# A change to a kernel

A Trainium2 kernel in raw Bass. Each change is traced through the code before it is run; then its result is given, and at the end why.

## The inputs

From the reference program:

~~~python
kernel_name = 'mk_rec_standalone_d1_rec_r8_4e9ec5'
~~~

The reference program's inputs, by name, type and shape:

~~~text
r_price: float32 [2048, 1]
r_user_id: int32 [2048, 1]
r_item_id: int32 [2048, 1]
r_age: int32 [2048, 1]
r_gender: int32 [2048, 1]
r_city: int32 [2048, 1]
r_category: int32 [2048, 1]
r_brand: int32 [2048, 1]
r_hour: int32 [2048, 1]
r_device: int32 [2048, 1]
L0_rec_emb_user: float32 [12500, 16]
L0_rec_emb_item: float32 [6250, 16]
L0_rec_emb_age: float32 [10, 8]
L0_rec_emb_gender: float32 [3, 4]
L0_rec_emb_city: float32 [100, 8]
L0_rec_emb_category: float32 [50, 8]
L0_rec_emb_brand: float32 [1000, 8]
L0_rec_emb_hour: float32 [24, 4]
L0_rec_emb_device: float32 [5, 4]
L0_rec_w_dense: float32 [19943]
L0_rec_b_dense: float32 []
L0_rec_fm_v: float32 [19943, 16]
L0_rec_W1: float32 [77, 256]
L0_rec_b1: float32 [256]
L0_rec_W2: float32 [256, 128]
L0_rec_b2: float32 [128]
L0_rec_W3: float32 [128, 64]
L0_rec_b3: float32 [64]
L0_rec_Wo: float32 [64, 1]
L0_rec_bo: float32 [1]
~~~

## The kernel

This version passes the check below. Parts that the changes do not touch are left out, as marked.

~~~python
import numpy as np
import concourse.bass as bass
from concourse import mybir
from contextlib import ExitStack
P = 128
BATCH = 2048
TILES = BATCH // P
NAMES = ["user", "item", "age", "gender", "city", "category", "brand", "hour", "device"]
VOCABS = [12500, 6250, 10, 3, 100, 50, 1000, 24, 5]
DIMS = [16, 16, 8, 4, 8, 8, 8, 4, 4]
E = 16
NFEAT = len(NAMES)
NF = sum(VOCABS) + 1
OFFSET = [sum(VOCABS[:i]) for i in range(NFEAT)]
REC = 2 * E + 1
BRAND = NAMES.index("brand")
SMALL = [f for f in range(2, NFEAT) if f != BRAND]
TINY = [NAMES.index("age"), NAMES.index("gender"), NAMES.index("device")]
TINY_ROWS = max(VOCABS[f] for f in TINY)
SLOT_FEATS = TINY + [f for f in SMALL if f not in TINY] + [BRAND]
SMALL_EMB = sum(DIMS[f] for f in SMALL)
SMALL_COLS = SMALL_EMB + E + 1
CHUNK_A = {NAMES.index("city"): 0, NAMES.index("hour"): VOCABS[NAMES.index("city")]}
TINY_AT = VOCABS[NAMES.index("category")]
CHUNK_B = {NAMES.index("category"): 0} | {f: TINY_AT + i * TINY_ROWS for i, f in enumerate(TINY)}
ROWS_A = sum(VOCABS[f] for f in CHUNK_A)
ROWS_B = TINY_AT + len(TINY) * TINY_ROWS
BRAND_DIM = DIMS[BRAND]
BRAND_COLS = BRAND_DIM + E + 1
BLOCK = 8
BLOCK_SHIFT = 3
TAB_COLS = 2 * SMALL_COLS + BLOCK * BRAND_COLS
# ... lines 33 to 36 left out
COL_SMALL = COL_ITEM + REC
COL_PRICE = COL_SMALL + SMALL_EMB
COL_BRAND = COL_PRICE + 1
COL_BRAND_MACH = COL_BRAND + BRAND_DIM
DEEP = COL_BRAND_MACH - COL_DEEP
Z_COLS = COL_BRAND_MACH + MACH
H1, H2, H3 = 256, 128, 64
PAIR = 2
# ... lines 45 to 52 stand in the diff
C_SLOTV = C_IOTA + BLOCK
C_SLOTV1 = C_SLOTV + 1
C_CMP = C_SLOTV1 + 1
C_COLS = C_CMP + 3
PB1 = C_COLS
PB2, PB3, PWO = PB1 + 2, PB1 + 3, PB1 + 4
# ... lines 59 to 68 stand in the diff
    NS = len(SLOT_FEATS)
    with ExitStack() as ctx:
        def sb(name, shape, dt=fp32):
            return ctx.enter_context(nc.sbuf_tensor(name, shape, dt))
        def ps(name, shape):
# ... lines 74 to 82 stand in the diff
        w_sb = sb("w_sb", [P, W_COLS])
        w1s = w_sb[0:DEEP, 0:H1]
        w2s = w_sb[:, H1:H1 + 2 * H2].rearrange("p (c n) -> p c n", c=2)
        w3s = w_sb[:, H1 + 2 * H2:W_COLS]
# ... lines 87 to 92 stand in the diff
        pos = sb("pos", [P, NFEAT, TILES])
        low_ok = sb("low_ok", [P, NFEAT, TILES])
        valid = sb("valid", [P, NFEAT, TILES])
        same = sb("same", [P, NFEAT - 1, NFEAT - 1, TILES])
        dup = sb("dup", [P, NFEAT - 1, TILES])
        kept = sb("kept", [P, TILES, 2])
        bneg = sb("bneg", [P, TILES])
        bsum = sb("bsum", [P, TILES])
        bclip = sb("bclip", [P, TILES], i32)
        blow = sb("blow", [P, TILES], i32)
        bmask = sb("bmask", [P, TILES, BLOCK])
        below = sb("below", [P, NFEAT - 2, TILES])
        above = sb("above", [P, NFEAT - 2, TILES])
# ... lines 106 to 117 stand in the diff
        rest = [sb(f"rest{k}", [P, TAB_COLS]) for k in range(2)]
        prs = sb("prs", [P, TILES])
        prsq = sb("prsq", [P, TILES])
        prq = sb("prq", [P, TILES])
        vlsq = sb("vlsq", [P, E])
        vlq = sb("vlq", [P, 1])
        bsc = sb("bsc", [P, 1])
        base = sb("base", [P, TILES, E + 1])
        Z = sb("Z", [P, TILES, Z_COLS])
        XT = sb("XT", [DEEP, BATCH])
        h1 = sb("h1", [P, 2, BATCH])
        h2 = sb("h2", [P, BATCH])
        h3 = sb("h3", [2 * H3, GROUPS, P])
        bprod = sb("bprod", [P, 2, PAIR, BLOCK, BRAND_COLS])
# ... lines 132 to 135 left out
        S = sb("S", [P, TILES, E + 1])
# ... lines 137 to 141 left out
        gidx = sb("gidx", [P, NFEAT], i32)
        grow = sb("grow", [P, NFEAT, REC])
        gw = sb("gw", [P, NFEAT, E + 1])
        gsq = sb("gsq", [P, NFEAT, E])
        gq = sb("gq", [P, 1])
        gsum = sb("gsum", [P, 1, E + 1])
        gsumsq = sb("gsumsq", [P, E])
        gs = sb("gs", [P, 1])
        psF = [ps(f"psF{i}", [P, 512]) for i in range(2)]
        psX = ps("psX", [P, 512])
# ... lines 152 to 159 stand in the diff
            return slice(STARTS[g] * P, (STARTS[g] + SIZES[g]) * P)
        def brand_ps(g):
            return psF[g % 2][:, 0:SIZES[g] * BLOCK * BRAND_COLS]
# ... lines 163 to 187 stand in the diff
        front_done = sem("front_done")
        brand_ready = sem("brand_ready")
        front_read = sem("front_read")
        small_read = sem("small_read")
        xt_done = sem("xt_done")
        xt_ready = sem("xt_ready")
        h1_done = sem("h1_done")
        h1a_ready = sem("h1a_ready")
        h1b_ready = sem("h1b_ready")
        h2_done = sem("h2_done")
        h2_ready = sem("h2_ready")
        h3_done = sem("h3_done")
        h3_ready = sem("h3_ready")
        deep_done = sem("deep_done")
        gidx_ready = sem("gidx_ready")
        grow_in = sem("grow_in")
        pool_turn = sem("pool_turn")
        gdve_done = sem("gdve_done")
# ... lines 206 to 228 stand in the diff
        @block.gpsimd
        def _(pool):
            nc.gpsimd.memset(ident[:, :], 0.0).then_inc(ident0, 1)
            nc.gpsimd.memset(ones[:, :], 1.0).then_inc(ones_ready, 1)
            pool.wait_ge(ident0, 1)
            nc.gpsimd.affine_select(out=ident[:, :], in_=ident[:, :], compare_op=ALU.not_equal, fill=1.0, base=0,
                                    pattern=[[-1, P]], channel_multiplier=1).then_inc(ident_ready, 1)
# ... lines 236 to 246 stand in the diff
            with pool.If(outside_found > 0):
                with pool.Fori(0, TILES) as t:
                    pool.wait_ge(gidx_ready, t + 1)
                    pool.sem_inc(pool_turn, 1)
                    for f in range(NFEAT):
                        pool.indirect_dma_start(
                            out=grow[:, f, :], out_offset=None, in_=user_rec,
                            in_offset=bass.IndirectOffsetOnAxis(ap=gidx[:, f:f + 1], axis=0),
                        ).then_inc(grow_in, 16)
# ... lines 256 to 273 stand in the diff
                               small_ps(g)[:, :, 0:SMALL_EMB]).then_inc(small_read, 1)
            def xt_copy(g):
                act.wait_ge(xt_done, g + 1)
                nc.scalar.copy(XT[:, tokens(g)], psX[0:DEEP, 0:SIZES[g] * P]).then_inc(xt_ready, 1)
            def h1_relu(g, c):
                act.wait_ge(h1_done, 2 * g + c + 1)
                nc.scalar.activation(h1[:, c, tokens(g)], psH1[c][:, 0:SIZES[g] * P], ACT.Relu,
                                     bias=par[:, PB1 + c:PB1 + c + 1]).then_inc((h1a_ready, h1b_ready)[c], 1)
            def h2_relu(g):
                act.wait_ge(h2_done, g + 1)
                nc.scalar.activation(h2[:, tokens(g)], psH2[:, 0:SIZES[g] * P], ACT.Relu,
                                     bias=par[:, PB2:PB2 + 1]).then_inc(h2_ready, 1)
            def h3_relu(g):
                act.wait_ge(h3_done, g + 1)
                n = SIZES[g] * H3
                nc.scalar.activation(h3[0:n, g, :], psH3[0:n, 0:P], ACT.Relu,
                                     bias=par[0:n, PB3:PB3 + 1]).then_inc(h3_ready, 1)
            small_embeddings(0)
            for g in range(GROUPS + 1):
                if g < GROUPS:
# ... lines 294 to 296 left out
                if g + 1 < GROUPS:
                    small_embeddings(g + 1)
                if g < GROUPS:
                    h1_relu(g, 0)
                    if g < GROUPS - 1:
# ... lines 302 to 305 left out
        def _(dve):
            done = [0]
            def mark(ins):
                ins.then_inc(dve_done, 1)
                done[0] += 1
                return done[0]
            def bt(ap, n):
                return ap.unsqueeze(2).to_broadcast([ap.shape[0], ap.shape[1], n])
# ... lines 314 to 341 stand in the diff
            sv = small_tab[:, :, SMALL_EMB:SMALL_EMB + E]
            bv = brand_tab[:, :, BRAND_DIM:BRAND_DIM + E]
            mark(nc.vector.tensor_tensor(tsq[:, 0:2, :], sv, sv, ALU.mult))
            m = mark(nc.vector.tensor_tensor(tsq[:, 2:2 + BLOCK, :], bv, bv, ALU.mult))
            dve.wait_ge(dve_done, m)
            m = mark(nc.vector.reduce_sum(tsum[:, :], tsq[:, :, :], AX))
            dve.wait_ge(dve_done, m)
            sl = small_tab[:, :, SMALL_COLS - 1]
            bl = brand_tab[:, :, BRAND_COLS - 1]
            mark(nc.vector.scalar_tensor_tensor(out=sl, in0=tsum[:, 0:2], scalar=-0.5, in1=sl,
# ... lines 352 to 376 stand in the diff
                m = mark(nc.vector.tensor_tensor(above[:, :, :], small_ids, bt(cst[:, C_VOC + 2:C_VOC + NFEAT], TILES),
                                                 ALU.is_ge))
                dve.wait_ge(dve_done, m)
                mark(nc.vector.tensor_tensor(pos[:, :, :], pq[:, :, :], wrap[:, :, :], ALU.add))
                m = mark(nc.vector.tensor_tensor(outside[:, :, :], below[:, :, :], above[:, :, :], ALU.max))
                dve.wait_ge(dve_done, m)
                nc.vector.reduce_max(anyout[:, :], outside[:, :, :].rearrange("p f t -> p (f t)"), AX)\
                    .then_inc(anyout_ready, 1)
                mark(nc.vector.tensor_scalar(low_ok[:, :, :], pos[:, :, :], 0.0, None, ALU.is_ge))
                def compare(f):
                    n = NFEAT - 1 - f
                    return mark(nc.vector.tensor_tensor(same[:, f, 0:n, :], pos[:, f + 1:NFEAT, :],
                                                        pos[:, f:f + 1, :].to_broadcast([P, n, TILES]), ALU.is_equal))
                return compare(0), compare(1)
            def weights_of_rows(m):
# ... lines 392 to 394 left out
                def weight(f):
                    return mark(nc.vector.scalar_tensor_tensor(out=kept[:, :, f], in0=dup[:, f, :], scalar=0.0,
                                                               in1=valid[:, f, :], op0=ALU.is_equal, op1=ALU.mult))
                dve.wait_ge(dve_done, m)
                mark(nc.vector.scalar_tensor_tensor(out=valid[:, :, :], in0=pos[:, :, :], scalar=float(NF - 2),
                                                    in1=low_ok[:, :, :], op0=ALU.is_le, op1=ALU.mult))
                duplicated(0)
                m = duplicated(1)
                dve.wait_ge(dve_done, m)
                weight(0)
                return weight(1)
            def price_terms():
                vl = lastb[:, 0:E]
                mark(nc.vector.tensor_scalar(prs[:, :], pr[:, :], 0.001, None, ALU.mult))
                mark(nc.vector.tensor_tensor(vlsq[:, :], vl, vl, ALU.mult))
                m = mark(nc.vector.tensor_tensor(bsc[:, :], lastb[:, E + 1:E + 2], lastb[:, E + 2:E + 3], ALU.add))
                dve.wait_ge(dve_done, m)
                mark(nc.vector.tensor_tensor(base[:, :, :], bt(prs[:, :], E + 1),
                                             lastb[:, 0:E + 1].unsqueeze(1).to_broadcast([P, TILES, E + 1]), ALU.mult))
                mark(nc.vector.tensor_tensor(prsq[:, :], prs[:, :], prs[:, :], ALU.mult))
                m = mark(nc.vector.reduce_sum(vlq[:, :], vlsq[:, :], AX))
                dve.wait_ge(dve_done, m)
                m = mark(nc.vector.tensor_scalar(prq[:, :], prsq[:, :], vlq[:, 0:1], -0.5, ALU.mult, ALU.mult))
# ... lines 418 to 434 stand in the diff
                dve.wait_ge(front_done, g + 1)
                prod = bprod[:, g % 2, 0:SIZES[g]]
                mark(nc.vector.tensor_tensor(
# ... lines 438 to 443 stand in the diff
                for t in range(SIZES[g]):
                    nc.vector.reduce_sum(Z[:, STARTS[g] + t, COL_BRAND:Z_COLS],
                                         prod[:, t].rearrange("p j c -> p c j"), AX).then_inc(brand_ready, 1)
            def h1b(g):
                dve.wait_ge(h1_done, 2 * g + 2)
                nc.vector.tensor_scalar(h1[:, 1, tokens(g)], psH1[1][:, 0:SIZES[g] * P], par[:, PB1 + 1:PB1 + 2],
                                        0.0, ALU.add, ALU.max).then_inc(h1b_ready, 1)
            def machine(groups):
                ts = slice(STARTS[groups[0]], STARTS[groups[-1]] + SIZES[groups[-1]])
                for g in groups:
                    dve.wait_ge(rows_in[g], SIZES[g] * 2 * 16)
                w = wrows[:, ts].rearrange("p t f c -> p (t f) c")
                pair = Z[:, ts, 0:2 * COL_ITEM_MACH].rearrange("p t (f c) -> p t f c", f=2)[:, :, :, 0:MACH]
                m = mark(nc.vector.tensor_tensor(
                    wrows[:, ts], pair, kept[:, ts, :].unsqueeze(3).to_broadcast([P, ts.stop - ts.start, 2, MACH]), ALU.mult))
                dve.wait_ge(dve_done, m)
                mark(nc.vector.tensor_tensor(rsq[:, ts].rearrange("p t f c -> p (t f) c"), w[:, :, 0:E], w[:, :, 0:E],
                                             ALU.mult))
                m = mark(nc.vector.tensor_tensor(S[:, ts, :], wrows[:, ts, 0, :], wrows[:, ts, 1, :], ALU.add))
                dve.wait_ge(dve_done, m)
                mark(nc.vector.reduce_sum(rq[:, ts], rsq[:, ts].rearrange("p t f c -> p t (f c)"), AX))
                m = mark(nc.vector.tensor_tensor(S[:, ts, :], S[:, ts, :], front[:, ts, :], ALU.add))
                dve.wait_ge(dve_done, m)
                m = mark(nc.vector.tensor_tensor(S[:, ts, :], S[:, ts, :], Z[:, ts, COL_BRAND_MACH:Z_COLS], ALU.add))
                dve.wait_ge(dve_done, m)
                m = mark(nc.vector.tensor_tensor(ssq[:, ts, :], S[:, ts, 0:E], S[:, ts, 0:E], ALU.mult))
                dve.wait_ge(dve_done, m)
                m = mark(nc.vector.reduce_sum(sq[:, ts], ssq[:, ts, :], AX))
                dve.wait_ge(dve_done, m)
                m = mark(nc.vector.tensor_tensor(sq[:, ts], sq[:, ts], rq[:, ts], ALU.subtract))
# ... lines 474 to 484 stand in the diff
            dve.wait_ge(dve_done, m)
# ... lines 486 to 497 stand in the diff
                if g in MACHINE_AFTER:
                    m = machine(MACHINE_AFTER[g])
            dve.wait_ge(dve_done, m)
            with dve.If(outside_found > 0):
                step = [0]
                def link(ins):
                    step[0] += 1
                    ins.then_inc(gdve_done, 1)
                    dve.wait_ge(gdve_done, step[0])
                for f in range(NFEAT - 1):
                    n = NFEAT - 1 - f
                    link(nc.vector.tensor_tensor(same[:, f, 0:n, :], pos[:, f + 1:NFEAT, :],
                                                 pos[:, f:f + 1, :].to_broadcast([P, n, TILES]), ALU.is_equal))
                    link(nc.vector.reduce_max(dup[:, f, :], same[:, f, 0:n, :].rearrange("p g t -> p t g"), AX))
                    link(nc.vector.scalar_tensor_tensor(out=gkept[:, :, f], in0=dup[:, f, :], scalar=0.0,
                                                        in1=valid[:, f, :], op0=ALU.is_equal, op1=ALU.mult))
                link(nc.vector.tensor_copy(gkept[:, :, NFEAT - 1], valid[:, NFEAT - 1, :]))
                before, steps = step[0], 10
                with dve.Fori(0, TILES) as t:
                    at = [before]
                    def chain(ins):
# ... lines 519 to 525 stand in the diff
                        gw[:, :, :], grow[:, :, 0:E + 1],
                        gkept[:, bass.ds(t, 1), :].rearrange("p a f -> p (a f)").unsqueeze(2)
                        .to_broadcast([P, NFEAT, E + 1]), ALU.mult))
                    chain(nc.vector.tensor_tensor(gsq[:, :, :], gw[:, :, 0:E], gw[:, :, 0:E], ALU.mult))
                    chain(nc.vector.reduce_sum(gq[:, :], gsq[:, :, :].rearrange("p f c -> p (f c)"), AX))
                    chain(nc.vector.reduce_sum(gsum[:, 0, :], gw[:, :, :].rearrange("p f c -> p c f"), AX))
                    chain(nc.vector.tensor_tensor(gsum[:, :, :], gsum[:, :, :], base[:, bass.ds(t, 1), :], ALU.add))
                    chain(nc.vector.tensor_tensor(gsumsq[:, :], gsum[:, 0, 0:E], gsum[:, 0, 0:E], ALU.mult))
                    chain(nc.vector.reduce_sum(gs[:, :], gsumsq[:, :], AX))
                    chain(nc.vector.tensor_tensor(gs[:, :], gs[:, :], gq[:, :], ALU.subtract))
                    chain(nc.vector.scalar_tensor_tensor(out=fm[:, bass.ds(t, 1)], in0=gs[:, :], scalar=0.5,
                                                         in1=gsum[:, 0, E:E + 1], op0=ALU.mult, op1=ALU.add))
                    assert at[0] - before == steps
            dve.wait_ge(deep_done, GROUPS)
# ... lines 540 to 566 stand in the diff
            def transposes(g):
                pe.wait_ge(brand_ready, STARTS[g] + SIZES[g])
                pe.wait_ge(small_read, g + 1)
                pe.wait_ge(rows_in[g], SIZES[g] * 2 * 16)
                if g >= 1:
                    pe.wait_ge(xt_ready, g)
                for t in range(SIZES[g]):
                    last = nc.tensor.transpose(psX[0:DEEP, t * P:(t + 1) * P],
                                               Z[:, STARTS[g] + t, COL_DEEP:COL_BRAND_MACH], ident[:, :])
                last.then_inc(xt_done, 1)
            def layer1(g):
# ... lines 578 to 581 left out
                for c in range(2):
                    nc.tensor.matmul(psH1[c][:, 0:SIZES[g] * P], w1s[:, c * P:(c + 1) * P], XT[:, tokens(g)],
                                     start=True, stop=True).then_inc(h1_done, 1)
            def layer2(g):
                if g >= 1:
                    pe.wait_ge(h2_ready, g)
                n = SIZES[g] * P
                pe.wait_ge(h1a_ready, g + 1)
                nc.tensor.matmul(psH2[:, 0:n], w2s[:, 0, :], h1[:, 0, tokens(g)], start=True, stop=False)
                pe.wait_ge(h1b_ready, g + 1)
                nc.tensor.matmul(psH2[:, 0:n], w2s[:, 1, :], h1[:, 1, tokens(g)], start=False, stop=True)\
                    .then_inc(h2_done, 1)
            def layer3(g):
                if g >= 1:
                    pe.wait_ge(h3_ready, g)
                pe.wait_ge(h2_ready, g + 1)
                for i in range(SIZES[g]):
                    t = STARTS[g] + i
                    last = nc.tensor.matmul(psH3[i * H3:(i + 1) * H3, 0:P], w3s[:, :], h2[:, t * P:(t + 1) * P],
# ... lines 601 to 613 stand in the diff
            pe.wait_ge(w_in, 16)
            pe.wait_ge(facts_in, 16)
# ... lines 616 to 622 stand in the diff
                if g >= 2 and g != GROUPS - 1:
# ... lines 624 to 657 stand in the diff
    c[:, C_CMP + 2] = np.arange(P)
    return c
def lay_out(inputs):
    x = {k: np.asarray(v) for k, v in inputs.items()}
    ids = np.stack([x[f"r_{n}_id"] if f"r_{n}_id" in x else x[f"r_{n}"] for n in NAMES])[:, :, 0]
    by_tile = ids.reshape(NFEAT, P, TILES)
# ... lines 664 to 673 stand in the diff
    for k, feats in enumerate((CHUNK_A, CHUNK_B)):
        c0 = k * SMALL_COLS
        for f, at in feats.items():
            rows = slice(at, at + VOCABS[f])
            here = slice(OFFSET[f], OFFSET[f] + VOCABS[f])
            tables[rows, c0 + emb_at[f]:c0 + emb_at[f] + DIMS[f]] = emb[f]
            tables[rows, c0 + SMALL_EMB:c0 + SMALL_EMB + E] = fm_v[here]
            tables[rows, c0 + SMALL_COLS - 1:c0 + SMALL_COLS] = w_dense[here]
    here = slice(OFFSET[BRAND], OFFSET[BRAND] + VOCABS[BRAND])
    brand = np.concatenate([emb[BRAND], fm_v[here], w_dense[here]], 1)
    tables[0:VOCABS[BRAND] // BLOCK, 2 * SMALL_COLS:] = brand.reshape(VOCABS[BRAND] // BLOCK, BLOCK * BRAND_COLS)
    w1_at = [sum(DIMS[:f]) for f in range(NFEAT + 1)]
    order = [0, 1] + SMALL + [NFEAT] + [BRAND]
    w1 = [x["L0_rec_W1"][w1_at[f]:w1_at[f] + (DIMS + [1])[f]] for f in order]
    w1 = np.concatenate(w1[:2] + [np.zeros((MACH, H1), np.float32)] + w1[2:])
    weights = np.zeros((P, W_COLS), np.float32)
    weights[0:DEEP, 0:H1] = w1
    weights[:, H1:H1 + 2 * H2] = x["L0_rec_W2"].reshape(2, P, H2).transpose(1, 0, 2).reshape(P, -1)
    weights[:, H1 + 2 * H2:] = x["L0_rec_W3"]
    facts = np.zeros((P, FACTS), np.float32)
    facts[:, 0:C_COLS] = constants()
    facts[:, PB1:PB1 + 2] = x["L0_rec_b1"].reshape(2, P).T
    facts[:, PB2] = x["L0_rec_b2"]
    for i in range(2):
        facts[i * H3:(i + 1) * H3, PB3] = x["L0_rec_b3"]
# ... lines 699 to 708 stand in the diff
        "item_rec": records(1, ("embedding", "machine")),
        "tables": tables,
        "weights": weights,
    }
def kernel(**inputs):
    import concourse.bacc as _bacc
    from concourse.bass_utils import run_bass_kernel_spmd as _run
    nc = _bacc.Bacc("TRN2", target_bir_lowering=False, num_devices=1)
# ... lines 717 to 720 left out
~~~

## The check

Each version is built for the chip and then run in the instruction-level simulator with its race detector on. The run must end, and the outputs must be finite and agree with the reference within bounds. A version can fail by a data race, a semaphore race, a deadlock, NaN or inf, wrong values, a read of memory that it has not written, or a refusal by the build. The simulator fills memory that was never written with NaN and refuses most reads of bytes that still belong to an earlier tile. The race detector takes semaphore waits and drains, with what follows from them, as order. Queue order serves between TensorE's matmuls and transposes, except in the row-tile case below; on another engine it does not order a compute instruction's write after an earlier compute instruction's read, whatever the distance. It also counts as data races, when nothing orders them, two engines on one PSUM bank and 32-partition quadrant, reads included; two matmuls from different row tiles of one tiling mode into one bank and quadrant; and two Pool instructions in which different Q7 cores both read or both write the same 16 partitions, the cores being counted from each operand's start partition. A wait on an engine's compute instruction covers its earlier compute instructions. Most reads of SBUF or PSUM bytes last written under another tensor's name are refused, padding included.

## Change 1, to the kernel above

~~~diff
--- before.py
+++ after.py
@@ -45,8 +45,10 @@
 SIZES = [PAIR] * (TILES // PAIR - 1) + [1] * PAIR
 STARTS = [sum(SIZES[:g]) for g in range(len(SIZES))]
 GROUPS = len(SIZES)
+FLAG_GROUP = 4
 MACHINE_AFTER = {1: (0, 1), 3: (2, 3), 5: (4, 5), 7: (6,), 8: (7, 8)}
-HOT_AT = [0, 2, 6, 10, TILES]
+QUADS = 4
+QUAD = P // QUADS
 C_OFF = 0
 C_VOC = C_OFF + NFEAT
 C_IOTA = C_VOC + NFEAT
@@ -59,10 +61,15 @@
 P_PRICE = PWO + 2
 P_LAST = P_PRICE + TILES
 FACTS = P_LAST + E + 3
-INTS = NFEAT * TILES + P
+S_SHIFT = PAIR * P
+S_COLS = S_SHIFT + 1
+CHUNKS = 3
+SPARE = 4
 W_COLS = H1 + 2 * H2 + H3
-def rec_kernel(nc, ints, facts, user_rec, item_rec, tables, weights, scratch, out):
-    fp32, bf16, i32, u8 = mybir.dt.float32, mybir.dt.bfloat16, mybir.dt.int32, mybir.dt.uint8
+ID_SHIFT = NF + OFFSET[1]
+RECS = 2 * NF + OFFSET[1]
+def rec_kernel(nc, row_ids, slots, spread, ints, facts, user_rec, item_rec, tables, weights, out):
+    fp32, bf16, fp16, i32 = mybir.dt.float32, mybir.dt.bfloat16, mybir.dt.float16, mybir.dt.int32
     ALU = mybir.AluOpType
     ACT = mybir.ActivationFunctionType
     AX = mybir.AxisListType.X
@@ -74,9 +81,11 @@
             return ctx.enter_context(nc.psum_tensor(name, shape, fp32))
         def sem(name):
             return ctx.enter_context(nc.semaphore(name))
-        ints_sb = sb("ints_sb", [P, INTS], i32)
-        ids = ints_sb[:, 0:NFEAT * TILES].rearrange("p (f t) -> p f t", f=NFEAT)
-        slot_ids = ints_sb[0:NS * TILES, NFEAT * TILES:INTS]
+        rid_sb = sb("rid_sb", [P, 2, TILES], i32)
+        slot_sb = sb("slot_sb", [P, S_COLS], i32)
+        slot_ids = slot_sb[:, 0:S_SHIFT]
+        emap = sb("emap", [P, PAIR, CHUNKS, P], fp16)
+        ids = sb("ids", [P, NFEAT, TILES], i32)
         cst = par = sb("facts_sb", [P, FACTS])
         pr = cst[:, P_PRICE:P_LAST]
         lastb = cst[:, P_LAST:FACTS]
@@ -87,6 +96,8 @@
         tab = sb("tab", [P, TAB_COLS])
         ident = sb("ident", [P, P])
         ones = sb("ones", [P, 1])
+        rq2 = sb("rq2", [P, 2, TILES])
+        ridx = sb("ridx", [P, 2, TILES], i32)
         pq = sb("pq", [P, NFEAT, TILES])
         idx = sb("idx", [P, NFEAT, TILES], i32)
         wrap = sb("wrap", [P, NFEAT, TILES])
@@ -106,12 +117,12 @@
         outside = sb("outside", [P, NFEAT - 2, TILES])
         anyout = sb("anyout", [P, 1])
         flag = sb("flag", [1, 1], i32)
-        sneg = sb("sneg", [NS * TILES, P])
-        ssum = sb("ssum", [NS * TILES, P])
-        sclip = sb("sclip", [NS * TILES, P], i32)
-        s8 = sb("s8", [NS * TILES, P], u8)
-        idrow = [sb(f"idrow{c}", [P, BATCH], u8) for c in range(3)]
-        hot = [sb(f"hot{c}", [P, BATCH], bf16) for c in range(3)]
+        sneg = sb("sneg", [P, PAIR * P])
+        ssum = sb("ssum", [P, PAIR * P])
+        sclip = sb("sclip", [P, PAIR * P], i32)
+        shigh = sb("shigh", [P, PAIR * P], i32)
+        s16 = sb("s16", [P, PAIR * P], fp16)
+        hot = sb("hot", [P, TILES, CHUNKS, P], bf16)
         tsq = sb("tsq", [P, 2 + BLOCK, E])
         tsum = sb("tsum", [P, 2 + BLOCK])
         part = [sb(f"part{k}", [P, TAB_COLS], bf16) for k in range(3)]
@@ -152,8 +163,12 @@
         psH1 = [ps(f"psH1{c}", [P, 512]) for c in range(2)]
         psH2 = ps("psH2", [P, 512])
         psH3 = ps("psH3", [P, 512])
-        psY = ps("psY", [P, 512])
-        psFlag = psY[0:1, 511:512]
+        psY = psH3[:, P:P + TILES]
+        psFlag = psF[FLAG_GROUP % 2][0:1, 511:512]
+        psId = ps("psId", [P, 512])
+        def ids_ps(t):
+            bank = (psId, psH1[0], psH1[1], psH2)[t] if t < SPARE else psId
+            return bank[:, 0:CHUNKS * P].rearrange("p (c n) -> p c n", c=CHUNKS)
         def tiles(g):
             return slice(STARTS[g], STARTS[g] + SIZES[g])
         def tokens(g):
@@ -163,25 +178,26 @@
         def small_ps(g):
             o = PAIR * BLOCK * BRAND_COLS
             return psF[g % 2][:, o:o + SIZES[g] * SMALL_COLS].rearrange("p (t c) -> p t c", t=SIZES[g])
+        rid_in = sem("rid_in")
+        slot_in = sem("slot_in")
+        emap_in = sem("emap_in")
         ints_in = sem("ints_in")
         facts_in = sem("facts_in")
         tab_in = sem("tab_in")
         w_in = sem("w_in")
         dve_done = sem("dve_done")
         idx_ready = sem("idx_ready")
-        s8_ready = sem("s8_ready")
-        scratch_ready = sem("scratch_ready")
-        idrow_in = [sem(f"idrow_in{c}") for c in range(3)]
+        shigh_ready = sem("shigh_ready")
+        s16_ready = sem("s16_ready")
+        spread_done = sem("spread_done")
         hot_ready = sem("hot_ready")
         tab_summed = sem("tab_summed")
         part_ready = sem("part_ready")
         rest_ready = sem("rest_ready")
-        tab_ready = sem("tab_ready")
         ident0 = sem("ident0")
         ident_ready = sem("ident_ready")
         ones_ready = sem("ones_ready")
         anyout_ready = sem("anyout_ready")
-        flag_sum = sem("flag_sum")
         flag_ready = sem("flag_ready")
         zprice_ready = sem("zprice_ready")
         rows_in = [sem(f"rows_in{g}") for g in range(GROUPS)]
@@ -206,23 +222,12 @@
         y_ready = sem("y_ready")
         out_done = sem("out_done")
         block = ctx.enter_context(nc.Block())
-        def spread(eng, chunk, at, n, f):
-            s = SLOT_FEATS.index(f)
-            eng.dma_start(idrow[chunk][at:at + n, :], scratch[s:s + 1, :].to_broadcast([n, BATCH]))\
-               .then_inc(idrow_in[chunk], 16)
         @block.sync
         def _(sp):
-            sp.dma_start(ints_sb[:, :], ints).then_inc(ints_in, 16)
-            sp.dma_start(tab[:, :], tables).then_inc(tab_in, 16)
-            sp.wait_ge(s8_ready, 1)
-            sp.dma_start(scratch.rearrange("f (t p) -> (f t) p", p=P), s8[:, :]).then_inc(scratch_ready, 16)
-            sp.wait_ge(scratch_ready, 16)
-            spread(sp, 2, 0, P, BRAND)
-            category = NAMES.index("category")
-            spread(sp, 1, 0, VOCABS[category], category)
-            sp.dma_start(idrow[1][TINY_AT:ROWS_B, :],
-                         scratch[0:len(TINY), :].unsqueeze(1).to_broadcast([len(TINY), TINY_ROWS, BATCH]))\
-              .then_inc(idrow_in[1], 16)
+            sp.dma_start(rid_sb[:, :, :], row_ids).then_inc(rid_in, 16)
+            sp.dma_start(slot_sb[:, :], slots).then_inc(slot_in, 16)
+            sp.dma_start(emap[:, :, :, :], spread).then_inc(emap_in, 16)
+            sp.dma_start(ids[:, :, :], ints).then_inc(ints_in, 16)
             sp.wait_ge(y_ready, 1)
             sp.dma_start(out.rearrange("(p t) -> p t", t=TILES), y[:, :]).then_inc(out_done, 16)
             sp.wait_ge(out_done, 16)
@@ -236,11 +241,11 @@
             for g in range(GROUPS):
                 for t in range(STARTS[g], STARTS[g] + SIZES[g]):
                     for f, table, at in ((0, user_rec, 0), (1, item_rec, COL_ITEM)):
-                        if t == 0:
-                            pool.wait_ge(idx_ready, f + 1)
+                        if t == 0 and f == 0:
+                            pool.wait_ge(idx_ready, 1)
                         pool.indirect_dma_start(
                             out=Z[:, t, at:at + REC], out_offset=None, in_=table,
-                            in_offset=bass.IndirectOffsetOnAxis(ap=idx[:, f, t:t + 1], axis=0),
+                            in_offset=bass.IndirectOffsetOnAxis(ap=ridx[:, f, t:t + 1], axis=0),
                         ).then_inc(rows_in[g], 16)
             pool.wait_ge(flag_ready, 1)
             outside_found = pool.value_load(flag[0:1, 0:1])
@@ -256,18 +261,18 @@
         @block.scalar
         def _(act):
             act.dma_start(cst[:, :], facts).then_inc(facts_in, 16)
+            act.dma_start(tab[:, :], tables).then_inc(tab_in, 16)
             act.dma_start(w_sb[:, :], weights).then_inc(w_in, 16)
             act.wait_ge(facts_in, 16)
             nc.scalar.copy(Z[:, :, COL_PRICE], pr[:, :]).then_inc(zprice_ready, 1)
+            act.wait_ge(shigh_ready, 1)
+            nc.scalar.copy(s16[:, :], shigh[:, :]).then_inc(s16_ready, 1)
             act.wait_ge(tab_summed, 1)
             nc.scalar.copy(part[0][:, :], tab[:, :]).then_inc(part_ready, 1)
-            act.wait_ge(scratch_ready, 16)
-            for f, at in CHUNK_A.items():
-                spread(act, 0, at, VOCABS[f], f)
             act.wait_ge(rest_ready, 1)
             nc.scalar.copy(part[1][:, :], rest[0][:, :]).then_inc(part_ready, 1)
             act.wait_ge(rest_ready, 2)
-            nc.scalar.copy(part[2][:, :], rest[1][:, :]).then_inc(tab_ready, 1)
+            nc.scalar.copy(part[2][:, :], rest[1][:, :]).then_inc(part_ready, 1)
             def small_embeddings(g):
                 act.wait_ge(front_read, g + 1)
                 nc.scalar.copy(Z[:, tiles(g), COL_SMALL:COL_PRICE],
@@ -314,28 +319,23 @@
             def remainder(k, src):
                 dve.wait_ge(part_ready, k + 1)
                 nc.vector.tensor_tensor(rest[k][:, :], src[:, :], part[k][:, :], ALU.subtract).then_inc(rest_ready, 1)
-            dve.wait_ge(ints_in, 16)
-            for f in range(2):
-                m = mark(nc.vector.tensor_scalar(pq[:, f, :], ids[:, f, :], float(OFFSET[f] + NF), 0.0, ALU.add, ALU.max))
-            for f in range(2):
-                dve.wait_ge(dve_done, m - 1 + f)
-                nc.vector.tensor_scalar(idx[:, f, :], pq[:, f, :], float(2 * NF - 1), None, ALU.min)\
-                    .then_inc(idx_ready, 1)
-            nslot = NS * TILES
+            dve.wait_ge(rid_in, 16)
+            m = mark(nc.vector.tensor_scalar(rq2[:, :, :], rid_sb[:, :, :], float(ID_SHIFT), 0.0, ALU.add, ALU.max))
+            dve.wait_ge(dve_done, m)
+            nc.vector.tensor_scalar(ridx[:, :, :], rq2[:, :, :], float(RECS - 1), None, ALU.min).then_inc(idx_ready, 1)
+            dve.wait_ge(slot_in, 16)
             dve.wait_ge(facts_in, 16)
-            m = mark(nc.vector.tensor_scalar(sneg[:, :], slot_ids[:, :], 0.0, cst[0:nslot, C_SLOTV:C_SLOTV + 1],
+            m = mark(nc.vector.tensor_scalar(sneg[:, :], slot_ids, 0.0, cst[:, C_SLOTV:C_SLOTV + 1],
                                              ALU.is_lt, ALU.mult))
             dve.wait_ge(dve_done, m)
-            m = mark(nc.vector.tensor_tensor(ssum[:, :], sneg[:, :], slot_ids[:, :], ALU.add))
+            m = mark(nc.vector.tensor_tensor(ssum[:, :], sneg[:, :], slot_ids, ALU.add))
             dve.wait_ge(dve_done, m)
-            m = mark(nc.vector.tensor_scalar(sclip[:, :], ssum[:, :], 0.0, cst[0:nslot, C_SLOTV1:C_SLOTV1 + 1],
+            m = mark(nc.vector.tensor_scalar(sclip[:, :], ssum[:, :], 0.0, cst[:, C_SLOTV1:C_SLOTV1 + 1],
                                              ALU.max, ALU.min))
             dve.wait_ge(dve_done, m)
-            b0 = (NS - 1) * TILES
-            m = mark(nc.vector.tensor_scalar(sclip[b0:nslot, :], sclip[b0:nslot, :], BLOCK_SHIFT, None,
-                                             ALU.arith_shift_right))
-            dve.wait_ge(dve_done, m)
-            nc.vector.tensor_copy(s8[:, :], sclip[:, :]).then_inc(s8_ready, 1)
+            nc.vector.tensor_tensor(shigh[:, :], sclip[:, :],
+                                    slot_sb[:, S_SHIFT:S_COLS].to_broadcast([P, PAIR * P]),
+                                    ALU.arith_shift_right).then_inc(shigh_ready, 1)
             dve.wait_ge(tab_in, 16)
             small_tab = tab[:, 0:2 * SMALL_COLS].rearrange("p (a c) -> p a c", a=2)
             brand_tab = tab[:, 2 * SMALL_COLS:TAB_COLS].rearrange("p (a c) -> p a c", a=BLOCK)
@@ -352,25 +352,24 @@
                                                 op0=ALU.mult, op1=ALU.add))
             nc.vector.scalar_tensor_tensor(out=bl, in0=tsum[:, 2:2 + BLOCK], scalar=-0.5, in1=bl,
                                            op0=ALU.mult, op1=ALU.add).then_inc(tab_summed, 1)
-            bid = ids[:, BRAND, :]
-            m = mark(nc.vector.tensor_scalar(bneg[:, :], bid, 0.0, float(VOCABS[BRAND]), ALU.is_lt, ALU.mult))
-            dve.wait_ge(dve_done, m)
-            m = mark(nc.vector.tensor_tensor(bsum[:, :], bneg[:, :], bid, ALU.add))
-            dve.wait_ge(dve_done, m)
-            m = mark(nc.vector.tensor_scalar(bclip[:, :], bsum[:, :], 0.0, float(VOCABS[BRAND] - 1), ALU.max, ALU.min))
-            dve.wait_ge(dve_done, m)
-            m = mark(nc.vector.tensor_scalar(blow[:, :], bclip[:, :], BLOCK - 1, None, ALU.bitwise_and))
-            dve.wait_ge(dve_done, m)
-            remainder(0, tab)
-            mask_m = mark(nc.vector.tensor_tensor(
-                bmask[:, :, :], bt(blow[:, :], BLOCK),
-                cst[:, C_IOTA:C_IOTA + BLOCK].unsqueeze(1).to_broadcast([P, TILES, BLOCK]), ALU.is_equal))
-            remainder(1, rest[0])
+            def brand_masks():
+                dve.wait_ge(ints_in, 16)
+                bid = ids[:, BRAND, :]
+                m = mark(nc.vector.tensor_scalar(bneg[:, :], bid, 0.0, float(VOCABS[BRAND]), ALU.is_lt, ALU.mult))
+                dve.wait_ge(dve_done, m)
+                m = mark(nc.vector.tensor_tensor(bsum[:, :], bneg[:, :], bid, ALU.add))
+                dve.wait_ge(dve_done, m)
+                m = mark(nc.vector.tensor_scalar(bclip[:, :], bsum[:, :], 0.0, float(VOCABS[BRAND] - 1), ALU.max, ALU.min))
+                dve.wait_ge(dve_done, m)
+                m = mark(nc.vector.tensor_scalar(blow[:, :], bclip[:, :], BLOCK - 1, None, ALU.bitwise_and))
+                dve.wait_ge(dve_done, m)
+                return mark(nc.vector.tensor_tensor(
+                    bmask[:, :, :], bt(blow[:, :], BLOCK),
+                    cst[:, C_IOTA:C_IOTA + BLOCK].unsqueeze(1).to_broadcast([P, TILES, BLOCK]), ALU.is_equal))
             def weights_of_features():
-                m = mark(nc.vector.tensor_tensor(pq[:, :, :], ids, bt(cst[:, C_OFF:C_OFF + NFEAT], TILES), ALU.add))
-                dve.wait_ge(dve_done, m)
-                nc.vector.tensor_scalar(idx[:, 2:NFEAT, :], pq[:, 2:NFEAT, :], 0.0, float(2 * NF - 1),
-                                        ALU.max, ALU.min).then_inc(idx_ready, 1)
+                m = mark(nc.vector.tensor_tensor(pq[:, :, :], ids[:, :, :], bt(cst[:, C_OFF:C_OFF + NFEAT], TILES), ALU.add))
+                dve.wait_ge(dve_done, m)
+                mark(nc.vector.tensor_scalar(idx[:, :, :], pq[:, :, :], 0.0, float(2 * NF - 1), ALU.max, ALU.min))
                 mark(nc.vector.tensor_scalar(wrap[:, :, :], pq[:, :, :], float(NF), float(-NF), ALU.is_ge, ALU.mult))
                 small_ids = ids[:, 2:NFEAT, :]
                 mark(nc.vector.tensor_scalar(below[:, :, :], small_ids, 0.0, None, ALU.is_lt))
@@ -418,17 +417,12 @@
                 dve.wait_ge(dve_done, m)
                 return mark(nc.vector.scalar_tensor_tensor(out=base[:, :, E], in0=prq[:, :], scalar=bsc[:, 0:1],
                                                              in1=base[:, :, E], op0=ALU.add, op1=ALU.add))
-            def one_hot(b):
-                cols = slice(HOT_AT[b] * P, HOT_AT[b + 1] * P)
-                for c, n, loads in ((2, P, 1), (0, ROWS_A, 2), (1, ROWS_B, 2)):
-                    if b == 0:
-                        dve.wait_ge(idrow_in[c], 16 * loads)
-                    nc.vector.tensor_tensor(hot[c][0:n, cols], idrow[c][0:n, cols],
-                                            cst[0:n, C_CMP + c:C_CMP + c + 1]
-                                            .to_broadcast([n, cols.stop - cols.start]), ALU.is_equal)\
-                        .then_inc(hot_ready, 1)
+            def one_hot(t):
+                dve.wait_ge(spread_done, t + 1)
+                nc.vector.tensor_tensor(hot[:, t], ids_ps(t),
+                                        cst[:, C_CMP:C_CMP + CHUNKS].unsqueeze(2).to_broadcast([P, CHUNKS, P]),
+                                        ALU.is_equal).then_inc(hot_ready, 1)
             def flag_copy():
-                dve.wait_ge(flag_sum, 1)
                 nc.vector.tensor_copy(flag[:, :], psFlag).then_inc(flag_ready, 1)
             def brand_block(g):
                 ts = tiles(g)
@@ -438,6 +432,8 @@
                     prod.rearrange("p t j c -> p (t j) c"), brand_ps(g).rearrange("p (a c) -> p a c", c=BRAND_COLS),
                     bt(bmask[:, ts, :].rearrange("p t j -> p (t j)"), BRAND_COLS), ALU.mult))
                 m = done[0]
+                if g == FLAG_GROUP:
+                    flag_copy()
                 nc.vector.tensor_tensor(front[:, ts, :], small_ps(g)[:, :, SMALL_EMB:SMALL_COLS], base[:, ts, :],
                                         ALU.add).then_inc(front_read, 1)
                 dve.wait_ge(dve_done, m)
@@ -474,11 +470,17 @@
                 dve.wait_ge(dve_done, m)
                 return mark(nc.vector.scalar_tensor_tensor(out=fm[:, ts], in0=sq[:, ts], scalar=0.5,
                                                            in1=S[:, ts, E], op0=ALU.mult, op1=ALU.add))
-            m = price_terms()
+            remainder(0, tab)
             one_hot(0)
             one_hot(1)
-            dve.wait_ge(dve_done, m)
+            remainder(1, rest[0])
+            one_hot(2)
+            one_hot(3)
+            mask_m = brand_masks()
+            m = price_terms()
+            dve.wait_ge(dve_done, max(m, mask_m))
             brand_block(0)
+            one_hot(4)
             brand_block(1)
             _, compared = weights_of_features()
             m = weights_of_rows(compared)
@@ -486,12 +488,12 @@
             for g in range(GROUPS):
                 if g == GROUPS - 1:
                     h1b(g)
-                if g == 0:
-                    flag_copy()
+                if 2 * g + 5 < TILES:
+                    one_hot(2 * g + 5)
                 if g + 2 < GROUPS:
                     brand_block(g + 2)
-                if g < 2:
-                    one_hot(g + 2)
+                if 2 * g + 6 < TILES:
+                    one_hot(2 * g + 6)
                 if g == GROUPS - 1:
                     dve.wait_ge(flag_ready, 1)
                     outside_found = dve.value_load(flag[0:1, 0:1])
@@ -519,7 +521,8 @@
                         at[0] += 1
                         ins.then_inc(gdve_done, 1)
                         dve.wait_ge(gdve_done, t * steps + at[0])
-                    chain(nc.vector.tensor_copy(gidx[:, :], idx[:, :, bass.ds(t, 1)].rearrange("p f a -> p (f a)")))
+                    chain(nc.vector.tensor_scalar(gidx[:, :], idx[:, :, bass.ds(t, 1)].rearrange("p f a -> p (f a)"),
+                                                  float(ID_SHIFT - NF), None, ALU.add))
                     dve.sem_inc(gidx_ready, 1)
                     dve.wait_ge(grow_in, (t + 1) * (NFEAT * 16))
                     chain(nc.vector.tensor_tensor(
@@ -540,27 +543,36 @@
             nc.vector.tensor_tensor(y[:, :], psY[:, 0:TILES], fm[:, :], ALU.add).then_inc(y_ready, 1)
         @block.tensor
         def _(pe):
+            def spread_ids(t):
+                q, h, i = t // (PAIR * PAIR), t // PAIR % PAIR, t % PAIR
+                rows = slice(q * QUAD, q * QUAD + PAIR * NS)
+                if t >= SPARE:
+                    pe.wait_ge(hot_ready, t)
+                for c in range(CHUNKS):
+                    last = nc.tensor.matmul(ids_ps(t)[:, c, :], emap[rows, h, c, :], s16[rows, i * P:(i + 1) * P],
+                                            start=True, stop=True)
+                last.then_inc(spread_done, 1)
             def lookups(g):
-                if g == 0:
-                    pe.wait_ge(tab_ready, 1)
                 if g >= 2:
                     pe.wait_ge(small_read, g - 1)
-                before = 3 * sum(a <= STARTS[g] for a in HOT_AT[1:])
-                pe.wait_ge(hot_ready, before + 1)
+                if g == FLAG_GROUP:
+                    pe.wait_ge(ones_ready, 1)
+                    pe.wait_ge(anyout_ready, 1)
+                    nc.tensor.matmul(psFlag, anyout[:, :], ones[:, :], start=True, stop=True)
+                pe.wait_ge(hot_ready, STARTS[g] + SIZES[g])
                 width = BLOCK * BRAND_COLS
-                def token_tile(t):
-                    return slice((STARTS[g] + t) * P, (STARTS[g] + t + 1) * P)
                 for t in range(SIZES[g]):
                     for k in range(3):
-                        nc.tensor.matmul(brand_ps(g)[:, t * width:(t + 1) * width], hot[2][:, token_tile(t)],
+                        if g == 0 and t == 0:
+                            pe.wait_ge(part_ready, k + 1)
+                        nc.tensor.matmul(brand_ps(g)[:, t * width:(t + 1) * width], hot[:, STARTS[g] + t, 2, :],
                                          part[k][:, 2 * SMALL_COLS:TAB_COLS], start=(k == 0), stop=(k == 2))
-                pe.wait_ge(hot_ready, before + 3)
                 for t in range(SIZES[g]):
                     for k in range(3):
-                        nc.tensor.matmul(small_ps(g)[:, t, :], hot[0][0:ROWS_A, token_tile(t)],
+                        nc.tensor.matmul(small_ps(g)[:, t, :], hot[0:ROWS_A, STARTS[g] + t, 0, :],
                                          part[k][0:ROWS_A, 0:SMALL_COLS], start=(k == 0), stop=False)
                     for k in range(3):
-                        last = nc.tensor.matmul(small_ps(g)[:, t, :], hot[1][0:ROWS_B, token_tile(t)],
+                        last = nc.tensor.matmul(small_ps(g)[:, t, :], hot[0:ROWS_B, STARTS[g] + t, 1, :],
                                                 part[k][0:ROWS_B, SMALL_COLS:2 * SMALL_COLS],
                                                 start=False, stop=(k == 2))
                 last.then_inc(front_done, 1)
@@ -601,13 +613,16 @@
                                             start=True, stop=True)
                 last.then_inc(h3_done, 1)
             def layer4(g):
-                if g == 0:
-                    pe.wait_ge(flag_ready, 1)
                 pe.wait_ge(h3_ready, g + 1)
                 n = SIZES[g]
                 nc.tensor.matmul(psY[:, tiles(g)], h3[0:n * H3, g, :], par[0:n * H3, PWO:PWO + n],
                                  start=True, stop=True).then_inc(deep_done, 1)
+            pe.wait_ge(emap_in, 16)
+            pe.wait_ge(s16_ready, 1)
+            for t in range(SPARE):
+                spread_ids(t)
             lookups(0)
+            spread_ids(4)
             lookups(1)
             pe.wait_ge(ident_ready, 1)
             pe.wait_ge(zprice_ready, 1)
@@ -616,7 +631,10 @@
             for g in range(GROUPS + 2):
                 if g < GROUPS:
                     transposes(g)
+                if 2 * g + 5 < TILES:
+                    spread_ids(2 * g + 5)
                 if g == 0:
+                    spread_ids(6)
                     lookups(2)
                 if 1 <= g <= GROUPS:
                     layer2(g - 1)
@@ -624,34 +642,44 @@
                     layer4(g - 2)
                 if g < GROUPS:
                     layer1(g)
-                if g == 0:
-                    pe.wait_ge(ones_ready, 1)
-                    pe.wait_ge(anyout_ready, 1)
-                    nc.tensor.matmul(psFlag, anyout[:, :], ones[:, :], start=True, stop=True).then_inc(flag_sum, 1)
                 if 1 <= g <= GROUPS:
                     layer3(g - 1)
                 if g == GROUPS - 1:
                     layer4(g - 2)
                 if 1 <= g < GROUPS - 2:
+                    if 2 * g + 6 < TILES:
+                        spread_ids(2 * g + 6)
                     lookups(g + 2)
 def build(nc, arrays):
     args = {name: nc.dram_tensor(name, a.shape, mybir.dt.from_np(a.dtype), kind="ExternalInput").ap()
             for name, a in arrays.items()}
-    scratch = nc.dram_tensor("slot_rows", (len(SLOT_FEATS), BATCH), mybir.dt.uint8, kind="Internal").ap()
     out = nc.dram_tensor("out", (BATCH,), mybir.dt.float32, kind="ExternalOutput").ap()
-    rec_kernel(nc, scratch=scratch, out=out, **args)
+    rec_kernel(nc, out=out, **args)
 def edge(table, before, after):
     return np.concatenate([np.repeat(table[:1], before, 0), table, np.repeat(table[-1:], after, 0)])
+def slot_rows():
+    n = len(SLOT_FEATS)
+    return [(q, h, s, q * QUAD + h * n + s) for q in range(QUADS) for h in range(PAIR) for s in range(n)]
+def spread_map():
+    m = np.zeros((P, PAIR, CHUNKS, P), np.float16)
+    for q, h, s, row in slot_rows():
+        f = SLOT_FEATS[s]
+        for k, feats in enumerate((CHUNK_A, CHUNK_B)):
+            if f in feats:
+                m[row, h, k, feats[f]:feats[f] + (TINY_ROWS if f in TINY else VOCABS[f])] = 1
+        if f == BRAND:
+            m[row, h, 2, :] = 1
+    return m
 def constants():
     c = np.zeros((P, C_COLS), np.float32)
     for f in range(NFEAT):
         c[:, C_OFF + f] = OFFSET[f] + NF
         c[:, C_VOC + f] = VOCABS[f]
     c[:, C_IOTA:C_IOTA + BLOCK] = np.arange(BLOCK)
-    for s, f in enumerate(SLOT_FEATS):
-        c[s * TILES:(s + 1) * TILES, C_SLOTV] = VOCABS[f]
-        c[s * TILES:(s + 1) * TILES, C_SLOTV1] = VOCABS[f] - 1
-    c[0:ROWS_B, C_CMP + 1] = -1
+    for q, h, s, row in slot_rows():
+        c[row, C_SLOTV] = VOCABS[SLOT_FEATS[s]]
+        c[row, C_SLOTV1] = VOCABS[SLOT_FEATS[s]] - 1
+    c[:, C_CMP:C_CMP + 2] = -1
     for k, feats in enumerate((CHUNK_A, CHUNK_B)):
         for f, at in feats.items():
             c[at:at + VOCABS[f], C_CMP + k] = np.arange(VOCABS[f])
@@ -664,10 +692,11 @@
     emb = [x[f"L0_rec_emb_{n}"] for n in NAMES]
     fm_v, w_dense = x["L0_rec_fm_v"], x["L0_rec_w_dense"][:, None]
     def records(f, order):
-        v, o = VOCABS[f], OFFSET[f]
-        rows = np.concatenate([edge(emb[f], NF + o - v, 0), edge(emb[f], 0, NF - o - v)])
+        v, before = VOCABS[f], ID_SHIFT - NF - OFFSET[f]
+        rows = np.concatenate([edge(emb[f], ID_SHIFT - v, 0), edge(emb[f], 0, RECS - ID_SHIFT - v)])
         machine = np.concatenate([fm_v, w_dense], 1)
-        parts = {"machine": np.concatenate([machine, machine]), "embedding": rows}
+        machine = edge(np.concatenate([machine, machine]), before, OFFSET[1] - before)
+        parts = {"machine": machine, "embedding": rows}
         return np.concatenate([parts[name] for name in order], 1)
     tables = np.zeros((P, TAB_COLS), np.float32)
     emb_at = {f: sum(DIMS[g] for g in SMALL[:i]) for i, f in enumerate(SMALL)}
@@ -699,10 +728,16 @@
         facts[i * H3:(i + 1) * H3, PWO + i] = x["L0_rec_Wo"][:, 0]
     facts[:, P_PRICE:P_LAST] = x["r_price"].reshape(P, TILES)
     facts[:, P_LAST:] = np.concatenate([fm_v[-1], w_dense[-1], x["L0_rec_b_dense"].reshape(1), x["L0_rec_bo"]])
-    ints = np.zeros((P, INTS), np.int32)
-    ints[:, 0:NFEAT * TILES] = by_tile.transpose(1, 0, 2).reshape(P, -1)
-    ints[0:len(SLOT_FEATS) * TILES, NFEAT * TILES:] = by_tile[SLOT_FEATS].transpose(0, 2, 1).reshape(-1, P)
+    ints = np.ascontiguousarray(by_tile.transpose(1, 0, 2), dtype=np.int32)
+    slots = np.zeros((P, S_COLS), np.int32)
+    for q, h, s, row in slot_rows():
+        first = (q * PAIR + h) * PAIR
+        slots[row, 0:S_SHIFT] = by_tile[SLOT_FEATS[s], :, first:first + PAIR].T.reshape(-1)
+        slots[row, S_SHIFT] = BLOCK_SHIFT if SLOT_FEATS[s] == BRAND else 0
     return {
+        "row_ids": np.ascontiguousarray(ints[:, 0:2]),
+        "slots": slots,
+        "spread": spread_map(),
         "ints": ints,
         "facts": facts,
         "user_rec": records(0, ("machine", "embedding")),
~~~

### Trace

**1. Hunks in order.**
- Constants: `FLAG_GROUP`, `QUADS`, `QUAD=32`, `S_SHIFT=256`, `S_COLS=257`, `CHUNKS=3`, `SPARE=4`, `ID_SHIFT`, `RECS`. Arguments `row_ids`, `slots`, `spread` come in and `scratch` goes.
- SBUF: `rid_sb`, `slot_sb`, `emap`, `ids`, `rq2`, `ridx`, `shigh`, `s16` are new, `hot`, `sneg`, `ssum` and `sclip` have new shapes, and `ints_sb`, `idrow` and `s8` go.
- PSUM: `psY` moves into `psH3[:, 128:144]`, `psFlag` into `psF[0]` column 511, and `psId` is a new bank.
- Semaphores: `rid_in`, `slot_in`, `emap_in`, `shigh_ready`, `s16_ready`, `spread_done` are new. `tab_ready`, `flag_sum`, `s8_ready`, `scratch_ready`, `idrow_in` go.
- Sync, Pool and scalar queues: four input loads, gathers through `ridx`, the `s16` copy, and the third part on `part_ready`.
- Vector: slot clipping, `brand_masks`, `one_hot(t)` per tile, `flag_copy` inside `brand_block(4)`, and a new issue order.
- Tensor: `spread_ids`, the flag matmul in `lookups(4)`, and `layer4` without its flag wait.
- Host: slot rows, spread map, padded records.

**2. Space.** PSUM holds psF 2, psX 1, psH1 2, psH2 1, psH3 1 and psId 1, which is 8 banks. In SBUF, `idrow` frees 3 × 2048 B, while `hot` stays at 16·3·128·2 = 12288 B. The additions are `emap` at 1536 B, `slot_sb` at 1028 B, and a few buffers of 128 to 1024 B. Growth is small.

**3. Gather indices.** `ridx = id + NF + 12500`, clamped to `RECS - 1`. For the user table, `before = ID_SHIFT - NF - 0 = 12500`, so the machine part is read at id + NF. For the item table `before = 0`, and the machine index is id + NF + OFFSET[1]. Both are the old values. The fallback adds `ID_SHIFT - NF = 12500` to `idx = id + OFFSET + NF` and lands on the same user rows. All values stay far below 2^24. One `idx_ready` increment covers both features, because `ridx` is written by one instruction.

**4. Slot path.** NS = 7, so a quadrant uses rows 32q to 32q+13. `shigh` waits for `sclip` through `dve_done`. Its inputs and output are int32 in SBUF and start at partition 0. The scalar queue waits for `shigh_ready`, writes all of `s16`, and the tensor queue waits for `s16_ready` and `emap_in`. The unused rows of `slots` are host zeros, so nothing unwritten is read. Values up to 124 are exact in fp16. Tile t = 4q + 2h + i matches `first = (q*PAIR+h)*PAIR`.

**5. Do the spread matmuls collide with each other or with readers?** Tiles 0 to 3 use psId, psH1[0], psH1[1] and psH2, all from row tile 0. `spread_ids(4)` moves to row tile 32 and writes psId after `wait_ge(hot_ready, 4)`, so one_hot(0) has read the bank and its matmuls ended before it. At t = 5, `hot_ready >= 5` puts one_hot(4) before the write; t = 15 waits for 15. Each output is 384 columns, inside one bank. The later use of psH1 and psH2 by the layers follows that same wait for 4. The row tile changes are therefore ordered by completed reads.

**6. Can the new order deadlock?**
- Start: `remainder(0)` needs part 1, which follows only the slot copy and `tab_summed`. one_hot(0) and (1) need spreads that need only `s16` and `emap`. `remainder(1)` lets part 3 finish. `lookups(0)` needs `hot_ready` 2 and `part_ready` 3, and both come before `brand_block(0)`.
- g = 0: PE spread 5 needs 5 hots. Spread 6 needs one_hot(5), which stands before `brand_block(2)`. `lookups(2)` needs 6, already there.
- g = 1: spreads 7 and 8 need 7 and 8 hots. `lookups(3)` needs 8, supplied by one_hot(7) before `brand_block(3)`.
- Last: spread 15 comes at g = 5, and one_hot(15) in DVE trip 5. `lookups(8)` at g = 6 needs 16.

No cycle is found.

**7. Flag inside psF[0].** Group data ends at column 400 + 106 = 506, below 511. `lookups(4)` waits for `small_read` 3, so ACT has read group 2, and DVE read it before through `front_read`. The flag matmul precedes the group's matmuls. Their start flag clears bits, not data: the Trainium skill's PSUM page says bytes not written keep their old data. `flag_copy` follows `front_done` 5 and precedes `front_read` 5, so ACT reads the bank only afterwards. Group 6 waits for `small_read` 5. `anyout_ready` is posted before the DVE loop. This removes the need for `flag_sum`.

**8. One-hot operands.** `one_hot` reads one PSUM input and one SBUF input, and writes bf16 to SBUF. `lookups` reads rows 0:124 and 0:80 of chunks 0 and 1, whose compare columns hold the table rows. Rows of these two chunks outside those ranges are not consumed.

**9. psY now shares a bank with psH3. Who touches that bank?** The accesses are layer3 writes at columns 0:128, layer4 writes at 128:144 over all partitions, `h3_relu` reads by ACT, and the final DVE read after `deep_done` 9. Single matmul groups on disjoint columns do no harm to each other's data.

For trips 2 to 7, `layer4(g-2)` stands before `layer3(g-1)`. At g = 2, layer4(0) waits for `h3_ready` 1, so h3_relu(0) has ended, and layer3(1) has not been issued. No ACT read is open. A middle trip, g = 5, has layer4(3) waiting for `h3_ready` 4, again with layer3(4) still ahead.

**10. The last trips.** The first call is guarded by `if g >= 2 and g != GROUPS - 1`. At g = 8 it is skipped, and the lines after layer1 are `layer3(g - 1)` followed by `if g == GROUPS - 1: layer4(g - 2)`. So PE issues:
- layer3(7): waits for `h3_ready` 7, writes psH3[0:64, 0:128], raises `h3_done` to 8.
- layer4(6): waits for `h3_ready` 7, already met, and writes psH3[:, 140:142] on partitions 0 to 127.

`h3_relu(7)` waits only for `h3_done >= 8`, then reads psH3[0:64, 0:128]. Its own `h3_ready` increment is the eighth, and layer4(6) does not wait for it. Nothing printed orders layer4(6) before the read either: its `deep_done` is awaited only by the final DVE step. ACT's reading and PE's writing thus share one bank in quadrants 0 and 1 with no order. The Trainium skill's PSUM page counts this as a collision even for disjoint columns.

**11. Could unseen ACT lines close it?** ACT's placement of `h3_relu` is left out. A read placed behind a wait for PE work of trip 9, such as h2_relu(8), would order it. The printed waits of `h3_relu` give no such order. At g = 9, layer4(7) waits for `h3_ready` 8 and is clean, and so is layer4(8) in trip 10.

**12. Weighing.** Values, indices, space and the flag path close. The removed `flag_ready` wait in layer4 belonged to the old shared bank and is not needed for the flag. The finding is the moved `psY`: layer4(6), issued just behind layer3(7), may write the psH3 bank while ACT reads it. The wait counts leave this open in every run. The forecast is a data race by PSUM bank conflict, with the omitted ACT lines the only doubt.

Verdict before the run: it fails with a data race (chance of passing: 7 in 100).

### Result

The version failed with a data race.

~~~text
PsumBankConflict: PSUM bank conflict (core 0): Activation READ(psH3) and the earlier PE WRITE(psH3) both use PSUM bank 6, partitions 0-31, and nothing orders them: the earlier instruction is PE instruction #265 and engine Activation is only synchronized with PE instructions through #264.
Prior Instruction I-1124 :  PE Matmult wait:S[h3_ready]>=7 out=[dt.float32@psH3_set+140:[[512, 128], [1, 2]]] in=[dt.float32@facts_sb_set+35:[[72, 128], [1, 2]], dt.float32@h3_set+768:[[1152, 128], [1, 128]]] start_tensor_calc=True stop_tensor_calc=True tile_size=(128, 128) tile_position=(0, 0)  update:S[deep_done]++1
Current Instruction I-324 : ACT Activation wait:S[h3_done]>=8 out=[dt.float32@h3_set+896:[[1152, 64], [1, 128]]] in=[dt.float32@psH3_set:[[512, 64], [1, 128]], dt.float32@facts_sb_set+34:[[72, 64], [1, 1]], 1, 0] func=ActivationFunctionType.Relu  update:S[h3_ready]++1
~~~

## Trying a fix

Step 10 found it: PE Matmult I-1124 at `psH3_set+140` is layer4(6), issued after layer3(7); `h3_relu(7)`, I-324, waits for `h3_done` 8, which covers PE only through #264. Step 9's order is needed in trip 8 too, and it adds no wait.

~~~diff
--- before.py
+++ after.py
@@ -643,8 +643,8 @@
                 if g < GROUPS:
                     layer1(g)
+                if g == GROUPS - 1:
+                    layer4(g - 2)
                 if 1 <= g <= GROUPS:
                     layer3(g - 1)
-                if g == GROUPS - 1:
-                    layer4(g - 2)
                 if 1 <= g < GROUPS - 2:
                     if 2 * g + 6 < TILES:
~~~

layer4(6) waits for `h3_ready` 7, so h3_relu(6) has read the bank, and layer3(7) behind it raises `h3_done` to 8, which covers both writes before h3_relu(7). layer3(7) already waits for `h3_ready` 7, so no new deadlock arises. Trips 9 and 10 keep their safe order, and no count or space changes. A hidden fault in the spread or flag paths is the remaining risk. Chance of passing: 91 in 100.

The patched version passed the check.

The run confirms that the data race is gone and that no further fault that the check sees hid behind it; the patched version was not run on a chip. It is a cure: layer4(6) now sits before layer3(7), so the wait of h3_relu(7) covers it. No wait is added and no part of the change is lost. Given up is the chance for h3_relu(7) to run beside layer4(6). No other printed trip puts `layer4` behind the `layer3` that releases an open read.

## Why change 1 failed

The deciding rule is the check's: two engines on one bank and one 32-partition quadrant, with nothing that orders them, are a data race; by the Trainium skill's PSUM page they collide when both access it at once, even at disjoint columns.

Before the change, `psY = ps("psY", [P, 512])` had a bank of its own, so the same late place of `layer4` in trip 8 was harmless.

On a chip. The page measures error 1004 and wrong reads when such accesses overlap, so a chip is exposed too, though this kernel was not run on one.

The trace in hindsight. The forecast was right, and by the real cause. Step 10 decided it, after step 9 cleared trips 2 to 7.

Step 2 is false in "Growth is small": it leaves out that `ints_sb` (1088 B) and `s8` (128 B) go too. By the declared shapes, 7360 B per partition go and 6596 B come, the wider `sneg`, `ssum` and `sclip` included, so SBUF use falls. No fault results.

Step 6 is false in "which follows only the slot copy and `tab_summed`": the scalar queue also waits for `facts_in` and runs the price copy first. No cycle results.

Step 11 depended on left-out ACT lines, and the message settles that doubt. The patched version keeps the flag path, spreads and gathers, so steps 3 to 8 hide no fault that the check sees.

To carry over. When a change moves a PSUM result into a bank that another engine reads, check every trip, above all the last ones with a special order, for a matmul that writes a 32-partition quadrant of the reader, is issued after the matmul that releases the reader, and does not itself wait for the read to end. The reader's wait does not cover it, and disjoint columns do not help.
